# A change to a kernel

A Trainium2 kernel in Tile for eight cores. Each change is traced through the code before it is run; then its result is given, and at the end why.

## The inputs

From the reference program:

~~~python
kernel_name = 'mk_prb_d1_jaxref_r4_f3f054'
_drawn_inputs = setup_float32
def setup_float32(seed: int=0):
    np.random.seed(seed)
    _w = jnp.asarray
    def _L0_attn_setup():
        import jax, jax.numpy as jnp
        import numpy as np
        LN_EPS = 1e-05
        def _phi(x):
            return jax.nn.elu(x) + 1.0
        key = jax.random.key(0)
        ks = jax.random.split(key, 5)
        B, N, D = (4, 2048, 256)
        s = 1.0 / np.sqrt(D)
        return {'H': jax.random.normal(ks[0], (B, N, D), dtype=jnp.float32), 'W_qkv': jax.random.normal(ks[1], (3 * D, D), dtype=jnp.float32) * s, 'b_qkv': jax.random.normal(ks[2], (3 * D,), dtype=jnp.float32) * 0.01, 'W_proj': jax.random.normal(ks[3], (D, D), dtype=jnp.float32) * s, 'b_proj': jax.random.normal(ks[4], (D,), dtype=jnp.float32) * 0.01, 'gamma': jnp.ones((D,), dtype=jnp.float32), 'beta': jnp.zeros((D,), dtype=jnp.float32)}
    _L0_attn_in = _L0_attn_setup()
    def _L0_ffn_setup():
        import jax, jax.numpy as jnp
        import numpy as np
        D_IN, D_HID = (256, 1024)
        def _ternary(key, shape):
            return jax.random.randint(key, shape, -1, 2).astype(jnp.float32)
        def _tlin(x, w, s):
            return jnp.einsum('bsi,oi->bso', x, w) * s
        key = jax.random.key(0)
        ks = jax.random.split(key, 12)
        inv = lambda fan: 1.0 / np.sqrt(fan).astype(np.float32)
        return {'x': jax.random.normal(ks[0], (4, 512, D_IN), dtype=jnp.float32), 'w1_w': _ternary(ks[1], (D_HID, D_IN)), 'w1_s': jax.random.uniform(ks[2], (D_HID,), dtype=jnp.float32) * inv(D_IN), 'w2_w': _ternary(ks[3], (D_HID, D_IN)), 'w2_s': jax.random.uniform(ks[4], (D_HID,), dtype=jnp.float32) * inv(D_IN), 'h1_w': _ternary(ks[5], (D_HID, D_HID)), 'h1_s': jax.random.uniform(ks[6], (D_HID,), dtype=jnp.float32) * inv(D_HID), 'h2_w': _ternary(ks[7], (D_HID, D_HID)), 'h2_s': jax.random.uniform(ks[8], (D_HID,), dtype=jnp.float32) * inv(D_HID), 'w3_w': _ternary(ks[9], (D_IN, D_HID)), 'w3_s': jax.random.uniform(ks[10], (D_IN,), dtype=jnp.float32) * inv(D_HID)}
    _L0_ffn_in = _L0_ffn_setup()
    _d = {'L0_attn_H': _L0_attn_in['H'], 'L0_attn_W_qkv': _L0_attn_in['W_qkv'], 'L0_attn_b_qkv': _L0_attn_in['b_qkv'], 'L0_attn_W_proj': _L0_attn_in['W_proj'], 'L0_attn_b_proj': _L0_attn_in['b_proj'], 'L0_attn_gamma': _L0_attn_in['gamma'], 'L0_attn_beta': _L0_attn_in['beta'], 'L0_ffn_w1_w': _L0_ffn_in['w1_w'], 'L0_ffn_w1_s': _L0_ffn_in['w1_s'], 'L0_ffn_w2_w': _L0_ffn_in['w2_w'], 'L0_ffn_w2_s': _L0_ffn_in['w2_s'], 'L0_ffn_h1_w': _L0_ffn_in['h1_w'], 'L0_ffn_h1_s': _L0_ffn_in['h1_s'], 'L0_ffn_h2_w': _L0_ffn_in['h2_w'], 'L0_ffn_h2_s': _L0_ffn_in['h2_s'], 'L0_ffn_w3_w': _L0_ffn_in['w3_w'], 'L0_ffn_w3_s': _L0_ffn_in['w3_s']}
    _x0 = _d['L0_attn_H']
    _d['L0_attn_H'] = jax.random.normal(jax.random.fold_in(jax.random.key(0), 1), (16, 512, 256), dtype=_x0.dtype)
    del _x0
    return _d
def setup_float32(seed=0):
    import zlib
    import numpy as np
    out = dict(_drawn_inputs(seed))
    spreads = {'L0_attn_gamma': (1.0, 0.2), 'L0_attn_beta': (0.0, 0.1)}
    factors = {}
    for name, (base, spread) in spreads.items():
        noise = np.random.default_rng([zlib.crc32(name.encode()), seed]).standard_normal(out[name].shape)
        drawn = base * np.exp(spread * noise) if base else spread * noise
        out[name] = jnp.asarray(drawn.astype(out[name].dtype))
    for name, factor in factors.items():
        out[name] = (out[name] * factor).astype(out[name].dtype)
    return out
def setup_inputs():
    return {k: jnp.asarray(v).astype(jnp.bfloat16) for k, v in setup_float32(0).items()}
~~~

## The kernel

This version passes the check below.

~~~python
from concourse import bass, mybir, masks
from concourse.replica_groups import get_cc_xor_peer_info
F32 = mybir.dt.float32
BF = mybir.dt.bfloat16
ACT = mybir.ActivationFunctionType
ALU = mybir.AluOpType
ET = mybir.EngineType
def input_shard_spec():
    return {"L0_attn_H": (("core_a", "core_b", "hbm"), None, None)}
def kernel(tc, ins, outs):
    nc = tc.nc
    x, out = ins["L0_attn_H"], outs[0]
    PS = bass.MemoryType.PSUM
    pid = nc.sync.snap(nc.sync.partition_id())
    with (
        tc.tile_pool(name="const", bufs=1) as cp,
        tc.tile_pool(name="wt", bufs=1) as wp,
        tc.tile_pool(name="act", bufs=1) as ap,
        tc.tile_pool(name="work", bufs=2) as wk,
        tc.tile_pool(name="dram", bufs=1, space=bass.MemoryType.DRAM) as dp,
        tc.tile_pool(name="psum", bufs=6, space=PS) as pp,
        tc.tile_pool(name="psum2", bufs=2, space=PS) as pq,
        tc.manual_schedule(engines={ET.Pool, ET.SP, ET.PE, ET.Activation, ET.DVE}),
    ):
        xin = ap.tile([128, 2, 4, 256], BF, name="xin")
        xr = x[:, :, :].rearrange("b (p j) d -> b p j d", j=4)
        nc.sync.dma_start(xin[:, 0, 0:2], xr[0][:, 0:2])
        nc.scalar.dma_start(xin[:, 0, 2:4], xr[0][:, 2:4])
        nc.gpsimd.dma_start(xin[:, 1], xr[1])
        mhalf = cp.tile([128, 4], F32, name="mhalf")
        nc.vector.memset(mhalf[:], -0.5)
        epsc = cp.tile([128, 1], F32, name="epsc")
        nc.vector.memset(epsc[:], 1e-5)
        tbl = cp.tile([128, 2], F32, name="tbl")
        nc.scalar.activation(tbl[:, 0:1], epsc[:], ACT.Sqrt, bias=epsc[:])
        ident = cp.tile([128, 128], BF, name="ident")
        masks.make_identity(nc, ident[:])
        mask = cp.tile([128, 128], BF, name="mask")
        nc.gpsimd.memset(mask[:], 1.0)
        nc.gpsimd.affine_select(out=mask[:], in_=mask[:], compare_op=ALU.is_ge, fill=0.0, base=0,
                                pattern=[[-16, 8], [0, 16]], channel_multiplier=1)
        nc.gpsimd.affine_select(out=mask[:], in_=mask[:], compare_op=ALU.is_ge, fill=0.0, base=15,
                                pattern=[[16, 8], [0, 16]], channel_multiplier=-1)
        mask8 = mask[:].rearrange("p (h v) -> p h v", v=16)[:, :, 0]
        junk = cp.tile([128, 512], BF, name="junk")
        nc.vector.memset(junk[:], 0.0)
        vec = cp.tile([16, 128], BF, name="vec")
        vec2 = cp.tile([18, 128], BF, name="vec2")
        nc.scalar.dma_start(vec[0:8, :], ins["L0_ffn_w1_s"][:].rearrange("(a b) -> a b", b=128))
        nc.scalar.dma_start(vec[8:16, :], ins["L0_ffn_w2_s"][:].rearrange("(a b) -> a b", b=128))
        w12 = wp.tile([128, 2, 2, 1024], BF, name="w12")
        wT = {"w1": w12[:, 0], "w2": w12[:, 1]}
        def loadT(key, name, rows, cols, r0=0, part=None, step=None):
            if key not in wT:
                wT[key] = wp.tile([128, cols // 128, rows], BF, name="wT_" + key)
            lo, hi = part or (0, rows)
            step = step or hi - lo
            for c in range(lo, hi, step):
                nc.sync.dma_start_transpose(wT[key][:, :, c : c + step], ins[name][r0 + c : r0 + c + step, :])
        def bcast(name, lo, hi):
            t = cp.tile([128, hi - lo], BF, name="bc_" + name)
            nc.sync.dma_start(t[:], ins[name][lo:hi].partition_broadcast(128))
            return t
        for part in ((0, 256), (256, 512), (512, 1024)):
            loadT("w1", "L0_ffn_w1_w", 1024, 256, part=part)
            loadT("w2", "L0_ffn_w2_w", 1024, 256, part=part)
        nc.sync.dma_start(vec2[0:8, :], ins["L0_ffn_h1_s"][:].rearrange("(a b) -> a b", b=128))
        nc.sync.dma_start(vec2[8:16, :], ins["L0_ffn_h2_s"][:].rearrange("(a b) -> a b", b=128))
        nc.sync.dma_start(vec2[16:18, :], ins["L0_attn_b_qkv"][0:256].rearrange("(a b) -> a b", b=128))
        bkv = bcast("L0_attn_b_qkv", 256, 768)
        beta = bcast("L0_attn_beta", 0, 256)
        loadT("q", "L0_attn_W_qkv", 256, 256)
        loadT("kv", "L0_attn_W_qkv", 512, 256, r0=256)
        loadT("h1", "L0_ffn_h1_w", 1024, 1024, step=256)
        s3 = bcast("L0_ffn_w3_s", 0, 256)
        bproj = bcast("L0_attn_b_proj", 0, 256)
        gamma = bcast("L0_attn_gamma", 0, 256)
        loadT("p", "L0_attn_W_proj", 256, 256)
        loadT("w3", "L0_ffn_w3_w", 256, 1024, step=128)
        loadT("h2", "L0_ffn_h2_w", 1024, 1024, step=256)
        wps = pp.tile([128, 512], F32, name="mm", tag="mm")
        for _ in range(9):
            nc.tensor.matmul(wps[:], junk[:, 0:128], junk[:], start=True, stop=True)
        xn = ap.tile([128, 2, 4, 256], BF, name="xn")
        xnT = ap.tile([128, 2, 2, 512], BF, name="xnT")
        sc = cp.tile([128, 34], F32, name="sc")
        bq1 = cp.tile([128, 2], F32, name="bq1")
        bk1 = cp.tile([128, 256], F32, name="bk1")
        mone = cp.tile([128, 1], F32, name="mone")
        nc.vector.memset(mone[:], -1.0)
        st = wk.tile([128, 8, 6], F32, name="st", bufs=1)
        mv = wk.tile([128, 8, 2], F32, name="mv", bufs=1)
        rs = wk.tile([128, 8], F32, name="rs", bufs=1)
        sd = wk.tile([128, 4], F32, name="sd", bufs=1)
        base = xn
        def ln_stats(b, js):
            for j in js:
                nc.vector.bn_stats(st[:, b * 4 + j], xin[:, b, j])
            for j in js:
                nc.vector.bn_aggr(mv[:, b * 4 + j], st[:, b * 4 + j])
        def ln_norm(b, j):
            i = b * 4 + j
            nc.vector.tensor_scalar(xn[:, b, j], xin[:, b, j], mv[:, i, 0:1], rs[:, i : i + 1],
                                    ALU.subtract, ALU.mult)
        def ln_tr(pt, b, j):
            for k in range(2):
                nc.tensor.transpose(pt[:, k, j % 2 * 128 : j % 2 * 128 + 128], xn[:, b, j, k * 128 : (k + 1) * 128],
                                    ident[:])
        def base_init(b):
            nc.gpsimd.tensor_tensor(base[:, b], base[:, b], xin[:, b], ALU.add)
            nc.gpsimd.tensor_tensor(base[:, b], base[:, b],
                                    beta[:].unsqueeze(1).to_broadcast([128, 4, 256]), ALU.add)
        for g in range(2):
            ln_stats(0, (2 * g, 2 * g + 1))
            nc.scalar.activation(sd[:, 2 * g : 2 * g + 2], mv[:, 2 * g : 2 * g + 2, 1], ACT.Sqrt, bias=epsc[:])
        pv = pp.tile([128, 512], BF, name="mm", tag="mm")
        for g in range(2):
            pt = pq.tile([128, 2, 256], BF, name="small", tag="small")
            nc.vector.reciprocal(rs[:, 2 * g : 2 * g + 2], sd[:, 2 * g : 2 * g + 2])
            for j in (2 * g, 2 * g + 1):
                ln_norm(0, j)
                ln_tr(pt, 0, j)
            if g == 0:
                nc.scalar.copy(xnT[:, :, 0, 0:256], pt[:])
                nc.tensor.transpose(pv[:, 0:16], vec[:], ident[:16, :16])
            else:
                nc.vector.tensor_copy(xnT[:, :, 0, 256:512], pt[:])
        nc.vector.tensor_copy(sc[:, 0:16], pv[:, 0:16])
        nc.scalar.activation(tbl[:, 1:2], epsc[:], ACT.Silu)
        ln_stats(1, range(4))
        ve1 = wk.tile([128, 4], F32, name="ve1", bufs=1)
        nc.vector.tensor_scalar(ve1[:], mv[:, 4:8, 1], 1e-5, None, ALU.add)
        nc.gpsimd.tensor_tensor(rs[:, 4:8], ve1[:], mhalf[:], ALU.pow)
        base_init(0)
        h = ap.tile([128, 2, 8, 512], BF, name="h")
        g1 = ap.tile([128, 2, 8, 512], BF, name="g1")
        g2 = h
        def in_mm(ps, b, m, lo=0, hi=512):
            for w, p in zip(("w1", "w2"), ps):
                for k in range(2):
                    nc.tensor.matmul(p[:, lo:hi], wT[w][:, k, m * 128 : (m + 1) * 128], xnT[:, k, b, lo:hi],
                                     start=k == 0, stop=k == 1)
        def in_act(ps, b, m):
            s = wk.tile([128, 512], BF, name="silu")
            nc.scalar.activation(s[:], ps[0][:], ACT.Silu, scale=sc[:, m : m + 1])
            nc.vector.scalar_tensor_tensor(h[:, b, m], ps[1][:], sc[:, 8 + m : 9 + m], s[:], ALU.mult, ALU.mult)
        def in_ps():
            return [pp.tile([128, 512], F32, name="mm", tag="mm") for _ in range(2)]
        def ffn_in(b, m):
            ps = in_ps()
            in_mm(ps, b, m)
            in_act(ps, b, m)
        def mid_mm(b, w, src, m, lo=0, hi=512):
            p = pp.tile([128, 512], F32, name="mm", tag="mm")
            for k in range(8):
                nc.tensor.matmul(p[:, 0 : hi - lo], wT[w][:, k, m * 128 : (m + 1) * 128], src[:, b, k, lo:hi],
                                 start=k == 0, stop=k == 7)
            return p
        def mid_act(p, b, dst, so, m, lo=0, hi=512):
            nc.scalar.activation(dst[:, b, m, lo:hi], p[:, 0 : hi - lo], ACT.Gelu, scale=sc[:, so + m : so + m + 1])
        def h1(b, m):
            mid_act(mid_mm(b, "h1", h, m), b, g1, 16, m)
        def h2(b, m, lo=0, hi=512):
            mid_act(mid_mm(b, "h2", g1, m, lo, hi), b, g2, 24, m, lo, hi)
        sums = {}
        def weight_sums(w, eng, mps):
            if w not in sums:
                sums[w] = wp.tile([128, 4, 4, 512], BF, name=f"sums_{w}")
            lo, hi = wT[w][:, 0:4], wT[w][:, 4:8]
            a11, a12, a21, a22 = lo[:, :, 0:512], hi[:, :, 0:512], lo[:, :, 512:1024], hi[:, :, 512:1024]
            s1, s2, s3, s4 = [sums[w][:, i] for i in range(4)]
            c = slice(256 * mps[0], 256 * mps[-1] + 256)
            eng.tensor_tensor(s3[:, :, c], a11[:, :, c], a21[:, :, c], ALU.subtract)
            eng.tensor_tensor(s1[:, :, c], a21[:, :, c], a22[:, :, c], ALU.add)
            eng.tensor_tensor(s2[:, :, c], s1[:, :, c], a11[:, :, c], ALU.subtract)
            eng.tensor_tensor(s4[:, :, c], a12[:, :, c], s2[:, :, c], ALU.subtract)
            return (a11, a12, a22, s1, s2, s3, s4)
        def token_sums(src, b, eng, n=256):
            lo, hi = src[:, b, 0:4], src[:, b, 4:8]
            b11, b12, b21, b22 = lo[:, :, 0:n], lo[:, :, n : 2 * n], hi[:, :, 0:n], hi[:, :, n : 2 * n]
            t1, t2, t3, t4 = [wk.tile([128, 4, 256], BF, name=f"t{i}_st")[:, :, 0:n] for i in range(4)]
            def first():
                eng.tensor_tensor(t3, b22, b12, ALU.subtract)
                eng.tensor_tensor(t1, b12, b11, ALU.subtract)
            def second():
                eng.tensor_tensor(t2, b22, t1, ALU.subtract)
                eng.tensor_tensor(t4, b21, t2, ALU.subtract)
            return (b11, b21, b22, t1, t2, t3, t4), first, second
        def prod(out, wgt, tok, mp, first=True, last=True):
            for i in range(2):
                m = 2 * mp + i
                for k in range(4):
                    nc.tensor.matmul(out[:, i], wgt[:, k, m * 128 : (m + 1) * 128], tok[:, k],
                                     start=first and i == 0 and k == 0, stop=last and k == 3, skip_group_check=True)
        pending = []
        def st_step(b, dst, so, ws, ts, mp, n=256, split=False):
            a11, a12, a22, s1, s2, s3, s4 = ws
            b11, b21, b22, t1, t2, t3, t4 = ts
            u2 = wk.tile([128, 2, 256], F32, name="u2")[:, :, 0:n]
            u3 = wk.tile([128, 2, 256], F32, name="u3")[:, :, 0:n]
            c2 = wk.tile([128, 2, 512], F32, name="c2")[:, :, 0 : 2 * n]
            def bank():
                return pp.tile([128, 2, 256], F32, name="mm", tag="mm")[:, :, 0:n]
            old = []
            def late():
                if old:
                    old.pop(0)()
                    return True
                return False
            def gelu(row, lo, hi, src):
                nc.scalar.activation(dst[:, b, row, lo:hi], src, ACT.Gelu, scale=sc[:, so + row : so + row + 1])
            def p1():
                prod(qa, a11, b11, mp, True, False)
                nc.scalar.copy(u2, qa)
            def p2():
                prod(qa, a12, b21, mp, False, True)
            qa = bank()
            if split:
                yield p1
                yield p2
                yield lambda: [gelu(2 * mp + i, 0, n, qa[:, i]) for i in range(2)]
                old[:], pending[:] = pending, []
            else:
                old[:], pending[:] = pending, []
                p1()
                yield
            if late():
                yield
            qb = bank()
            prod(qb, s3, t3, mp, True, False)
            yield
            if late():
                yield
            qc = bank()
            prod(qc, s2, t2, mp)
            nc.vector.tensor_tensor(u2, u2, qc, ALU.add)
            nc.vector.tensor_tensor(u3, u2, qb, ALU.add)
            yield
            if late():
                yield
            if not split:
                p2()
                for i in range(2):
                    gelu(2 * mp + i, 0, n, qa[:, i])
            qd = []
            def c22():
                qd.append(bank())
                prod(qd[0], s1, t1, mp, True, False)
                nc.vector.tensor_tensor(c2[:, :, n : 2 * n], u3, qd[0], ALU.add)
            def c21():
                prod(qb, a22, t4, mp, False, True)
                nc.vector.tensor_tensor(c2[:, :, 0:n], u2, qb, ALU.add)
                for i in range(2):
                    gelu(2 * mp + i + 4, 0, 2 * n, c2[:, i])
            def c12():
                prod(qd[0], s4, b22, mp, False, True)
                nc.vector.tensor_tensor(u2, u2, qd[0], ALU.add)
                for i in range(2):
                    gelu(2 * mp + i, n, 2 * n, u2[:, i])
            pending[:] = [c22, c21, c12]
            if not split:
                yield
        def st_flush():
            for f in pending:
                f()
                yield
            pending[:] = []
        w3s = wT["w3"]
        outb = base
        def w3_mm(ps, b, j, ks):
            for k in ks:
                nc.tensor.matmul(ps[:, 0:256], g2[:, b, k, j * 128 : (j + 1) * 128], w3s[:, k],
                                 start=k == 0, stop=k == 7)
        def w3_end(ps, b, j):
            nc.vector.tensor_tensor(outb[:, b, j], ps[:, 0:256], base[:, b, j], ALU.add)
        def ffn_out(b, j):
            ps = pq.tile([128, 512], F32, name="small", tag="small")
            w3_mm(ps, b, j, range(8))
            w3_end(ps, b, j)
        qT = ap.tile([128, 2, 2, 512], BF, name="qT")
        kk = ap.tile([128, 2, 4, 256], BF, name="kk")
        vv = ap.tile([128, 2, 4, 2, 129], BF, name="vv")
        att = xin
        scr = dp.tile([2, 512, 256], BF, name="scr")
        late_k = []
        def k_finish():
            while late_k:
                late_k.pop()()
        def attn_in(b, g):
            pk, pq_, pv_ = [pp.tile([128, 512], F32, name="mm", tag="mm") for _ in range(3)]
            kb = wk.tile([128, 2, 256], BF, name="kb")
            ek = wk.tile([128, 2, 256], BF, name="ek")
            eq = wk.tile([128, 512], BF, name="eq")
            for c, p in ((0, pk), (256, pv_)):
                for i in range(2):
                    j = 2 * g + i
                    for k in range(2):
                        nc.tensor.matmul(p[:, i * 256 : i * 256 + 256], xnT[:, k, b, j * 128 : (j + 1) * 128],
                                         wT["kv"][:, k, c : c + 256], start=k == 0, stop=k == 1)
                if c == 0:
                    nc.vector.tensor_tensor(kb[:], p[:].rearrange("p (i f) -> p i f", i=2),
                                            bk1[:].unsqueeze(1).to_broadcast([128, 2, 256]), ALU.add)
                    for k in range(2):
                        nc.tensor.matmul(pq_[:], wT["q"][:, k, g * 128 : (g + 1) * 128], xnT[:, k, b],
                                         start=k == 0, stop=k == 1)
                    nc.scalar.activation(eq[:], pq_[:], ACT.Exp, bias=sc[:, 32 + g : 33 + g])
                else:
                    for i in range(2):
                        nc.scalar.copy(vv[:, b, 2 * g + i, :, 0:128],
                                       p[:, i * 256 : i * 256 + 256].rearrange("p (i v) -> p i v", i=2))
            nc.scalar.activation(ek[:], kb[:], ACT.Exp, bias=mone[:])
            k_finish()
            nc.vector.tensor_scalar(eq[:], eq[:], 1.0, None, ALU.min)
            nc.vector.scalar_tensor_tensor(qT[:, b, g], pq_[:], bq1[:, g : g + 1], eq[:], ALU.add, ALU.max)
            def finish():
                nc.vector.tensor_scalar(ek[:], ek[:], 1.0, None, ALU.min)
                nc.vector.tensor_tensor(kk[:, b, 2 * g : 2 * g + 2], ek[:], kb[:], ALU.max)
            late_k.append(finish)
        def attn_mid(b):
            kvbds, k1ss = [], []
            for i in range(2):
                ps = pq.tile([128, 512], F32, name="small", tag="small")
                for j in range(4):
                    nc.tensor.matmul(ps[:, 0:129], kk[:, b, j, i * 128 : (i + 1) * 128], vv[:, b, j, i],
                                     start=j == 0, stop=j == 3)
                k1 = wk.tile([128, 1], F32, name="k1")
                nc.vector.tensor_copy(k1[:], ps[:, 128:129])
                k1s = wk.tile([128, 8], BF, name="k1s")
                nc.vector.tensor_scalar(k1s[:], mask8, k1[:], None, ALU.mult)
                kvf = wk.tile([128, 128], F32, name="kvf")
                nc.vector.scalar_tensor_tensor(kvf[:], bkv[:, 256 + i * 128 : 384 + i * 128], k1[:], ps[:, 0:128],
                                               ALU.mult, ALU.add)
                kvbd = wk.tile([128, 128], BF, name="kvbd")
                nc.vector.tensor_tensor(kvbd[:], kvf[:], mask[:], ALU.mult)
                kvbds.append(kvbd)
                k1ss.append(k1s)
            yield
            pd = pq.tile([128, 512], F32, name="small", tag="small")
            for i in range(2):
                for j in range(4):
                    nc.tensor.matmul(pd[:, j * 16 + i * 8 : j * 16 + i * 8 + 8], qT[:, b, i, j * 128 : (j + 1) * 128],
                                     k1ss[i][:], start=True, stop=True)
            den = wk.tile([128, 64], F32, name="den")
            nc.vector.tensor_scalar(den[:], pd[:, 0:64], 1e-6, None, ALU.max)
            rec = wk.tile([128, 64], F32, name="rec")
            nc.vector.reciprocal(rec[:], den[:])
            yield
            rv = rec[:].rearrange("p (j i h) -> p j i h", j=4, i=2)
            flat = att[:, b].rearrange("p j d -> p (j d)")
            av = flat.rearrange("p (i h j v) -> p j i h v", i=2, h=8, j=4)
            dst = scr[b].rearrange("(h m) (l v) -> h (m l) v", h=16, v=16).rearrange("h (p j) v -> p h (j v)", p=128)
            av4 = flat.rearrange("p (h f) -> p h f", h=16)
            for i in range(2):
                po = pq.tile([128, 4, 128], F32, name="small", tag="small")
                for j in range(4):
                    nc.tensor.matmul(po[:, j], qT[:, b, i, j * 128 : (j + 1) * 128], kvbds[i][:], start=True, stop=True)
                nc.vector.tensor_tensor(av[:, :, i], po[:].rearrange("p j (h v) -> p j h v", h=8),
                                        rv[:, :, i].unsqueeze(3).to_broadcast([128, 4, 8, 16]), ALU.mult)
                nc.sync.dma_start(dst[:, 8 * i : 8 * i + 8], av4[:, 8 * i : 8 * i + 8])
            nc.sync.dma_start_transpose(xnT[:, :, b], scr[b])
            yield
        def attn_out(b):
            t1 = wk.tile([128, 4, 256], F32, name="t1", bufs=1)
            st = wk.tile([128, 4, 6], F32, name="st2", bufs=1)
            mv = wk.tile([128, 4, 2], F32, name="mv2", bufs=1)
            for g in range(2):
                ps = pq.tile([128, 2, 256], F32, name="small", tag="small")
                for jj in range(2):
                    j = 2 * g + jj
                    for i in range(2):
                        nc.tensor.matmul(ps[:, jj], xnT[:, i, b, j::4], wT["p"][:, i, :],
                                         start=i == 0, stop=i == 1)
                nc.vector.tensor_tensor(t1[:, 2 * g : 2 * g + 2], ps[:],
                                        bproj[:].unsqueeze(1).to_broadcast([128, 2, 256]), ALU.add)
                for j in (2 * g, 2 * g + 1):
                    nc.vector.bn_stats(st[:, j], t1[:, j])
                for j in (2 * g, 2 * g + 1):
                    nc.vector.bn_aggr(mv[:, j], st[:, j])
                if g == 0:
                    yield
            ve = wk.tile([128, 4], F32, name="ve")
            nc.vector.tensor_scalar(ve[:], mv[:, :, 1], 1e-5, None, ALU.add)
            r = wk.tile([128, 4], F32, name="rstd")
            nc.gpsimd.tensor_tensor(r[:], ve[:], mhalf[:], ALU.pow)
            yield
            nb = wk.tile([128, 4], F32, name="nb")
            nc.vector.scalar_tensor_tensor(nb[:], mv[:, :, 0], -1.0, r[:], ALU.mult, ALU.mult)
            t2 = wk.tile([128, 4, 256], BF, name="t2", bufs=1)
            for j in range(4):
                nc.scalar.activation(t2[:, j], t1[:, j], ACT.Identity, scale=r[:, j : j + 1], bias=nb[:, j : j + 1])
            yield
            nc.vector.tensor_tensor(t2[:], t2[:], gamma[:].unsqueeze(1).to_broadcast([128, 4, 256]), ALU.mult)
            nc.gpsimd.tensor_tensor(base[:, b], base[:, b], t2[:], ALU.add)
            yield
        early = [in_ps() for _ in range(2)]
        for lo in (0, 256):
            for m in range(2):
                in_mm(early[m], 0, m, lo, lo + 256)
        for m in range(8):
            if m < 2:
                in_act(early[m], 0, m)
            else:
                ffn_in(0, m)
            if m in (2, 3):
                ln_norm(1, 2 * m - 4)
                ln_norm(1, 2 * m - 3)
            if m in (5, 6):
                pt = pq.tile([128, 2, 256], BF, name="small", tag="small")
                ln_tr(pt, 1, 2 * m - 10)
                ln_tr(pt, 1, 2 * m - 9)
                if m == 5:
                    nc.vector.tensor_copy(xnT[:, :, 1, 0:256], pt[:])
                else:
                    nc.scalar.copy(xnT[:, :, 1, 256:512], pt[:])
        base_init(1)
        nc.vector.memset(vv[:, :, :, :, 128:129], 1.0)
        ts0, f, g = token_sums(h, 0, nc.vector)
        for m in range(8):
            ffn_in(1, m)
            if m in (4, 6):
                (f if m == 4 else g)()
            if m == 3:
                pv2 = pq.tile([128, 512], BF, name="small", tag="small")
                nc.tensor.transpose(pv2[:, 0:18], vec2[:], ident[:18, :18])
                nc.vector.tensor_copy(sc[:, 16:34], pv2[:, 0:18])
                nc.vector.tensor_scalar(bq1[:], sc[:, 32:34], 1.0, None, ALU.add)
                nc.vector.tensor_scalar(bk1[:], bkv[:, 0:256], 1.0, None, ALU.add)
        def step(gen):
            next(gen, None)
        ws1 = weight_sums("h1", nc.gpsimd, [1])
        weight_sums("h1", nc.gpsimd, [0])
        ts1, f1, g1_ = token_sums(h, 1, nc.gpsimd)
        f1()
        g1_()
        ws2 = weight_sums("h2", nc.gpsimd, [0])
        weight_sums("h2", nc.gpsimd, [1])
        nc.gpsimd.tensor_tensor(w3s[:], wT["w3"][:], s3[:].unsqueeze(1).to_broadcast([128, 8, 256]), ALU.mult)
        mid0, mid1 = attn_mid(0), attn_mid(1)
        ao0, ao1 = attn_out(0), attn_out(1)
        sa, sb = [st_step(0, g1, 16, ws1, ts0, mp, split=True) for mp in (1, 0)]
        attn_in(0, 0)
        next(sa)()
        attn_in(0, 1)
        next(sb)()
        next(sa)()
        attn_in(1, 0)
        next(sb)()
        attn_in(1, 1)
        k_finish()
        next(sa)()
        next(sb)()
        ts2, f2, g2_ = token_sums(g1, 0, nc.vector)
        ts3, f3, g3_ = token_sums(g1, 1, nc.vector, 224)
        do = lambda gen: lambda: step(gen)
        nop = lambda: None
        fill = [nop] * 52
        for i, fn in {1: do(mid0), 4: do(mid0), 6: do(mid0), 9: do(mid1), 11: do(mid1), 14: do(mid1), 16: f2,
                      20: g2_, 23: do(ao0), 27: do(ao0), 28: f3, 29: do(ao0), 30: g3_,
                      33: do(ao0), 34: do(ao1), 37: do(ao1), 40: do(ao1), 46: do(ao1)}.items():
            fill[i] = fn
        def run(gen):
            for _ in gen:
                if fill:
                    fill.pop(0)()
        run(sa)
        run(sb)
        for mp in (1, 0):
            run(st_step(1, g1, 16, ws1, ts1, mp))
        for mp in (0, 1):
            run(st_step(0, g2, 24, ws2, ts2, mp))
        pieces = [(0, 0, 4)] + [(1, j, j + 1) for j in range(4)]
        groups = [[(1, 8)]] * 4 + [[(1, 4), (4, 8)]]
        ev2 = ap.tile([128, 14, 256], BF, name="ev2")
        dead0 = sums["h1"][:].rearrange("p s k o -> p (s k o)")
        dead1 = w12[:].rearrange("p w k (o f) -> p (w k o) f", f=256)
        every = [[dead0[:, 0 : 7 * 1024].rearrange("p (r f) -> p r f", r=7)]]
        every += [[dead1[:, 0:7]], [dead1[:, 7:14]], [ev2[:, 0:7]], [ev2[:, 7:10], ev2[:, 10:14]]]
        flat = [e for es in every for e in es]
        orr = out[:, :, :].rearrange("(r b) (p j) d -> b p r j d", b=2, j=4)
        with tc.collective(replica_groups=[list(range(8))], shared_outs=flat, sems=len(flat)) as cc:
            sems = iter(cc.sems)
            sem = [[next(sems) for _ in gs] for gs in groups]
            def send(i, cuts=1):
                b, lo, hi = pieces[i]
                n = (hi - lo) * 256 // cuts
                for arm in tc.SwitchCoreId([ET.Pool], n=512):
                    r = arm.logical % 8
                    for gi, (glo, ghi) in enumerate(groups[i]):
                        e = every[i][gi]
                        if r == 0:
                            cc.wait_entry_barrier(synchronizes=[e])
                            total = 0
                            for q in range(glo, ghi):
                                peer = get_cc_xor_peer_info(arm.logical ^ q, q, node_id_4=arm.node_id_4)
                                total += cuts * bin(peer.peer_dma_mask).count("1")
                            cc.wait_inc(sem[i][gi], total, acquire=[e])
                        elif glo <= r < ghi:
                            peer = get_cc_xor_peer_info(arm.logical, r, node_id_4=arm.node_id_4)
                            src = outb[:, b, lo:hi].rearrange("p j d -> p (j d)")
                            for c in range(0, n * cuts, n):
                                cc.remote_dma(e[:, r - glo, c : c + n], src[:, c : c + n], remote_sem=sem[i][gi],
                                              pid=peer.peer_pid, routing_id=peer.peer_routing_id,
                                              dma_engine_mask=peer.peer_dma_mask)
            def store(i, parts):
                b, lo, hi = pieces[i]
                for gi in parts:
                    if gi < 0:
                        nc.sync.dma_start(orr[b][:, 0, lo:hi], outb[:, b, lo:hi], cond=pid == 0)
                        continue
                    glo, ghi = groups[i][gi]
                    nc.sync.dma_start(orr[b][:, glo:ghi, lo:hi].rearrange("p r j d -> p r (j d)"), every[i][gi],
                                      cond=pid == 0)
            run(st_step(1, g2, 24, ws2, ts3, 0, 224))
            for j in range(4):
                ffn_out(0, j)
            send(0)
            store(0, (-1, 0))
            run(st_step(1, g2, 24, ws2, ts3, 1, 224))
            run(st_flush())
            assert not fill
            h2(1, 0, 448, 512)
            for j in range(3):
                ffn_out(1, j)
                send(j + 1)
                store(j + 1, (-1, 0))
            for m in range(1, 8):
                h2(1, m, 448, 512)
            pa, pb = [pq.tile([128, 512], F32, name="small", tag="small") for _ in range(2)]
            for ps, c, ks in ((pa, 0, range(7)), (pb, 128, range(3)), (pa, 0, (7,)), (pb, 128, range(3, 8))):
                for k in ks:
                    nc.tensor.matmul(ps[:, 0:128], g2[:, 1, k, 384:512], w3s[:, k, c : c + 128],
                                     start=k == 0, stop=k == 7)
                if ks[-1] == 7:
                    nc.vector.tensor_tensor(outb[:, 1, 3, c : c + 128], ps[:, 0:128], base[:, 1, 3, c : c + 128],
                                            ALU.add)
            send(4, 2)
            store(4, (-1, 0, 1))
~~~

## The check

Each version is built for the chip and then run in the instruction-level simulator with its race detector on. The run must end, and the outputs must be finite and agree with the reference within bounds. A version can fail by a data race, a semaphore race, a deadlock, NaN or inf, wrong values, a read of memory that it has not written, or a refusal by the build. The simulator fills memory that was never written with NaN and refuses most reads of bytes that still belong to an earlier tile. Tile gives a tile its slot at its first write; tiles of one tag take their slots in the order in which the code first writes them, while other ready work may be reordered; a deadlock over slots is found when the kernel is built.

## Change 1, to the kernel above

~~~diff
--- before.py
+++ after.py
@@ -250,8 +250,9 @@
             def c21():
                 prod(qb, a22, t4, mp, False, True)
                 nc.vector.tensor_tensor(c2[:, :, 0:n], u2, qb, ALU.add)
-                for i in range(2):
-                    gelu(2 * mp + i + 4, 0, 2 * n, c2[:, i])
+                for lo, hi in ((0, n), (n, 2 * n)) if n < 256 else ((0, 2 * n),):
+                    for i in range(2):
+                        gelu(2 * mp + i + 4, lo, hi, c2[:, i, lo:hi])
             def c12():
                 prod(qd[0], s4, b22, mp, False, True)
                 nc.vector.tensor_tensor(u2, u2, qd[0], ALU.add)
@@ -260,11 +261,6 @@
             pending[:] = [c22, c21, c12]
             if not split:
                 yield
-        def st_flush():
-            for f in pending:
-                f()
-                yield
-            pending[:] = []
         w3s = wT["w3"]
         outb = base
         def w3_mm(ps, b, j, ks):
@@ -453,7 +449,7 @@
         ts3, f3, g3_ = token_sums(g1, 1, nc.vector, 224)
         do = lambda gen: lambda: step(gen)
         nop = lambda: None
-        fill = [nop] * 52
+        fill = [nop] * 49
         for i, fn in {1: do(mid0), 4: do(mid0), 6: do(mid0), 9: do(mid1), 11: do(mid1), 14: do(mid1), 16: f2,
                       20: g2_, 23: do(ao0), 27: do(ao0), 28: f3, 29: do(ao0), 30: g3_,
                       33: do(ao0), 34: do(ao1), 37: do(ao1), 40: do(ao1), 46: do(ao1)}.items():
@@ -516,14 +512,18 @@
             send(0)
             store(0, (-1, 0))
             run(st_step(1, g2, 24, ws2, ts3, 1, 224))
-            run(st_flush())
             assert not fill
+            for f in pending:
+                f()
             h2(1, 0, 448, 512)
             for j in range(3):
                 ffn_out(1, j)
                 send(j + 1)
                 store(j + 1, (-1, 0))
-            for m in range(1, 8):
+                if j == 0:
+                    for m in (1, 2):
+                        h2(1, m, 448, 512)
+            for m in range(3, 8):
                 h2(1, m, 448, 512)
             pa, pb = [pq.tile([128, 512], F32, name="small", tag="small") for _ in range(2)]
             for ps, c, ks in ((pa, 0, range(7)), (pb, 128, range(3)), (pa, 0, (7,)), (pb, 128, range(3, 8))):
~~~

### Trace

1. The hunks, in order.
 - `c21`: the one Gelu per row over `0:2*n` becomes two half-width Gelus per row when `n < 256`. It reads the fp32 tile `c2` and writes `dst[:, b, row, lo:hi]`. No new tile or tag.
 - `st_flush` is deleted. It ran the closures in `pending`, yielding after each, and then cleared the list.
 - `fill = [nop] * 52` becomes 49 entries.
 - The flush call is replaced by `for f in pending: f()`, now after `assert not fill`.
 - `h2(1, m, 448, 512)` for m = 1, 2 moves into the `j == 0` trip, after its `send`/`store`. The later loop starts at 3. It touches tag "mm" (6 banks), `g1`, `g2` and `wT["h2"]`.

2. Hunk 1, shapes. `for lo, hi in ((0, n), (n, 2 * n)) if n < 256 else ((0, 2 * n),):` parses as a conditional expression yielding a tuple of pairs. For n = 256 the only pair is (0, 512), and `c2[:, i, 0:512]` is the old operand. For n = 224 the pairs are (0, 224) and (224, 448). `c2` is the view `[:, :, 0 : 2 * n]` of a [128, 2, 512] fp32 tile, so it has 448 columns and both slices are in bounds. Source and destination both have 224 columns. `lo` and `hi` are locals of `c21`; `n`, `mp`, `so` and `dst` come from the enclosing step, so a closure of a 256 step run inside a 224 step keeps n = 256. The operands are SBUF fp32 in and SBUF bf16 out on ScalarE, with element-aligned starts (224*4 and 224*2 bytes).

3. Is all of `c2` written before the new Gelus read it? `pending[:] = [c22, c21, c12]` fixes the order. `c22` writes `c2[:, :, n : 2 * n]`, `c21` writes `c2[:, :, 0:n]`, and the Gelus follow. With n = 224 that covers 0:224 and 224:448, exactly what is read. The cross-engine waits from VectorE to ScalarE come from Tile's tracking of each access. Closed by the two `tensor_tensor` lines.

4. Does the split leave a destination column unwritten? Rows `2*mp+i+4` get 0:224 and 224:448, the union being the old 0:448. Columns 448:512 come from `h2` as before. The per-row scale `sc[:, so + row : so + row + 1]` is unchanged. The order is now row 4, row 5 over the first half, then row 4, row 5 over the second half; the regions are disjoint, so no value depends on that.

5. Hunks 2 and 3: does `assert not fill` hold with 49 entries? `run` pops one entry per yield, so the yields must be counted.
 - `sa` and `sb` are split. `next(sa)()` is written three times, which takes `p1`, `p2` and the Gelu lambda; the same holds for `sb`. None of those pops.
 - `run(sa)`: the body after the third yield does `old[:], pending[:] = pending, []` with `pending` empty, so `late()` is false every time. Yields follow `qb` and `qc`: 2. There is no final yield, because `if not split` guards it.
 - `run(sb)`: `old` now holds the three closures of `sa`. Yields: late, qb, late, qc, late: 5. Running total 7.
 - A non-split step: after `p1` 1, late 1, `qb` 1, late 1, `qc` 1, late 1, last 1: 7. Its predecessor always leaves three closures.
 - Non-split steps: two for `(1, g1)`, two for `(0, g2)`, two for `(1, g2)`: 6 * 7 = 42.
 The total is 7 + 42 = 49. The old list had 3 more for the flush. The last two `run` calls bring the pops to 49, so the list is empty at the assert. The highest real entry is index 46, below 49, so `fill[i] = fn` stays in range and no filler function is lost. Positions of earlier entries are unchanged.

6. Hunk 4: is the last step's work still issued? When `run(st_step(1, g2, 24, ws2, ts3, 1, 224))` ends, `pending` holds `c22`, `c21`, `c12` of mp = 1, since its generator assigned them before its last yield. The loop calls each once, in that order. The removed flush ran the same calls with nops between. `pending` not being cleared matters only if a later `st_step` took it up or it were run again; neither occurs below. `f` rebinds the name that once held `first` from `token_sums`; its use `(f if m == 4 else g)()` is finished, and the fill dictionary holds `f2` and `f3`. No call to `st_flush` is left.

7. Tags across the flush. `c22` takes one "mm" bank by `bank()`, and `qb` is still open with its first half accumulated; `c21` closes it. That sequence is identical to the old one. Then `h2(1, 0, 448, 512)` takes the next "mm" tile. Nothing is held open after `c12`.

8. Hunk 5: operands of the moved `h2` calls, m = 1 and 2. `mid_mm` reads `wT["h2"][:, k, m*128 : ...]` and `g1[:, 1, k, 448:512]` for k 0..7. Rows 0..7 of `g1[:, 1]` over 0:512 were written by the two `(1, g1)` steps, whose last closures ran inside the first `(0, g2)` step. `wT["h2"]` is loaded once and no line writes it again: `weight_sums` writes `sums`, and the remote buffers are `sums["h1"]`, `w12` and `ev2`. Could an arriving remote write hit an `h2` operand? No listed buffer overlaps `wT["h2"]`, `g1` or `g2`.

9. Does the moved write collide with an `ffn_out` read? `h2(1, m, 448, 512)` writes `g2[:, 1, m, 448:512]`. `ffn_out(1, j)` for j = 0, 1, 2 reads columns 0:128, 128:256 and 256:384. These are disjoint, so the move changes no value. The tail product reads `g2[:, 1, k, 384:512]`, which needs m = 0..7 first: m = 0 before the loop, 1 and 2 at j = 0, and 3..7 by `range(3, 8)`. All eight rows, each once. The `range(3)` and `range(3, 8)` there are k splits, both after those writes.

10. `g2 = h`: are earlier readers of `h[:, 1]` at 448:512 done? They were `ts1` tiles and views used in the `(1, g1)` products, much earlier on TensorE; Tile holds the write-after-read. Columns of m = 1, 2 are treated like those of m = 0, which was already before the loop.

11. Slots and progress. Each `h2` takes one "mm" bank and frees it by its own Gelu on ScalarE, issued right after. `ffn_out` uses "small" (2 banks) freed by a VectorE add. Could core 0 hang, since Pool sits in `cc.wait_inc`? The moved work is on TensorE and ScalarE only, and no Pool instruction feeds it. The senders' `remote_dma` waits for `outb[:, 1, j]`, which depends on `ffn_out`; that depends on TensorE, and TensorE may wait for ScalarE's Gelus of m = 1, 2, which wait only for TensorE's earlier matmuls. No cycle. Separate live tiles lie in separate banks, and within one tile Tile serializes the two engines that use its bank; accumulation starts with `start=k == 0` in each tile's own bank, which the Trainium skill's PSUM page says clears that bank's bits only.

12. Collective counts: `send` and `store` are untouched, `pieces` and `groups` are the same, and the `j == 0` send still precedes the j = 1 one. Semaphore totals do not move.

13. Weighing. The two places that could fail are the exact yield count, closed at 49 = 2 + 5 + 42, and the row coverage of `g2[:, 1, :, 448:512]`, closed by 0, (1, 2) and `range(3, 8)`. The riskiest new access is the half-width Gelu read `c2[:, i, lo:hi]`, closed by the two writes of `c2` preceding it. No fault is found; the forecast is a pass.

Verdict before the run: it passes the check (chance of passing: 95 in 100).

### Result

The version passed the check.

## Why change 1 passed

A near version read memory that it had not written, or went out of bounds:

~~~text
concourse.bass_interp.WorkerFailure: Worker process crashed during simulation: 1 (exit code 1), 2 (exit code 1), 3 (exit code 1), 4 (exit code 1), 5 (exit code 1), 6 (exit code 1), 7 (exit code 1), 8 (exit code 1)
Worker 1 raised RuntimeError: Attempt to read data for sbuf tensor c2_1877 (id: 147) accessed memory that's potentially conflicting with
- c2_1057 (line 201, id: 131)
(The other workers' errors are in this exception's `raised`, and on stderr.)
~~~

From that version to this one:

~~~diff
--- before.py
+++ after.py
@@ -251,6 +251,7 @@
                 prod(qb, a22, t4, mp, False, True)
                 nc.vector.tensor_tensor(c2[:, :, 0:n], u2, qb, ALU.add)
-                for i in range(2):
-                    gelu(2 * mp + i + 4, 0, 2 * n, c2[:, i])
+                for lo, hi in ((0, n), (n, 2 * n)) if n < 256 else ((0, 2 * n),):
+                    for i in range(2):
+                        gelu(2 * mp + i + 4, lo, hi, c2[:, i, lo:hi])
             def c12():
                 prod(qd[0], s4, b22, mp, False, True)
@@ -513,7 +514,7 @@
             run(st_step(1, g2, 24, ws2, ts3, 1, 224))
             assert not fill
+            for f in pending:
+                f()
             h2(1, 0, 448, 512)
-            for i in (1, 0, 2):
-                pending[i]()
             for j in range(3):
                 ffn_out(1, j)
~~~

The risk is `c21`: its Gelus read both halves of `c2`, while it writes only `c2[:, :, 0:n]`. The other half, `c2[:, :, n : 2 * n]`, is written by `c22`. The line that keeps this right is `for f in pending:` over `pending[:] = [c22, c21, c12]`, so `c22` is issued before `c21`. The passing kernel had the same order through `st_flush`.

The near version ran `for i in (1, 0, 2): pending[i]()`, which is `c21`, `c22`, `c12`. Its Gelus read `c2[:, i]` over columns 0:448 when only 0:224 had been written in that tile. The work pool has two slots for the tag `c2`, so the rest still held an older `c2`. The message names exactly this: a read of `c2_1877` conflicting with `c2_1057`. The message gives no closure, but `c2_1877` must be the last step's tile: every earlier step's closures run in list order through `late`, with `c22` first.

The rule comes from the check and the message: for most reads, a tile's bytes must be written under that tile before they are read.

The split Gelu alone would not have helped, because its second pair `(n, 2 * n)` still reads `c22`'s half inside `c21`; that combination was not run. The shortened filler also holds: 2 + 5 + 6 * 7 = 49 yields match `fill = [nop] * 49`.

On a chip. No chip run of this version is shown, and a pass in the simulator leaves that open.

The trace in hindsight. The forecast was right. Step 3 decided it: it named `c22` as the writer of the upper half and took the order from `pending`; step 6 showed the loop keeps that order.

Step 10 is false: "They were `ts1` tiles and views used in the `(1, g1)` products". Rows 1 and 2 at columns 448:512 lie in `b12`, which no `prod` takes; its readers are the Pool subtractions in `first`.

Step 11 is false twice. "Pool sits in `cc.wait_inc`": by default that call only declares a count and holds no engine. "no Pool instruction feeds it": `g1` comes from products with `ws1`, which `weight_sums("h1", nc.gpsimd, ...)` writes.

The pass settles the doubts about the filler count and the moved `h2` calls.

To carry over. When deferred closures are run from a new loop, list which closure writes each part of a shared tile and check that every writer is issued before the closure that reads the whole of it; splitting the read does not replace that order.
